# A change to a kernel

A Trainium2 kernel in Tile. Each change is traced through the code before it is run; then its result is given, and at the end why.

## The inputs

The reference program's inputs, by name, type and shape:

~~~text
x: float32 [8, 256, 256]
ctx_1024: float32 [8, 256, 256]
mask_BxS2_bk0: bool [8, 256]
g_xattn: float32 [2]
g_ffn: float32 [2]
L0_xattn_Wq: float32 [256, 256]
L0_xattn_bq: float32 [256]
L0_xattn_Wk: float32 [256, 256]
L0_xattn_bk: float32 [256]
L0_xattn_Wv: float32 [256, 256]
L0_xattn_bv: float32 [256]
L0_xattn_Wp: float32 [256, 256]
L0_xattn_bp: float32 [256]
L0_ffn_router_w: float32 [8, 256]
L0_ffn_router_b: float32 [8]
L0_ffn_W: float32 [8, 256, 512]
L0_ffn_V: float32 [8, 256, 512]
L0_ffn_W_out: float32 [8, 512, 256]
L1_xattn_W_Q: float32 [256, 256]
L1_xattn_b_Q: float32 [256]
L1_xattn_W_K: float32 [256, 256]
L1_xattn_b_K: float32 [256]
L1_xattn_W_V: float32 [256, 256]
L1_xattn_b_V: float32 [256]
L1_xattn_W_O: float32 [256, 256]
L1_xattn_b_O: float32 [256]
L1_ffn_gate_w: float32 [16, 256]
L1_ffn_Wg: float32 [16, 1024, 256]
L1_ffn_Wu: float32 [16, 1024, 256]
L1_ffn_Wd: float32 [16, 256, 1024]
L1_ffn_Sg: float32 [512, 256]
L1_ffn_Su: float32 [512, 256]
L1_ffn_Sd: float32 [256, 512]
~~~

## The kernel

This version passes the check below. Parts that the changes do not touch are left out, as marked.

~~~python
from contextlib import ExitStack, nullcontext
import numpy as np
import concourse.bacc as bacc
import concourse.bass as bass
import concourse.tile as tile
from concourse import mybir
from concourse._compat import with_exitstack
from concourse.bass_utils import run_bass_kernel_spmd
from concourse.masks import make_identity
F32 = mybir.dt.float32
BF16 = mybir.dt.bfloat16
I32 = mybir.dt.int32
# ... lines 13 to 16 left out
PSUM = bass.MemoryType.PSUM
DRAM = bass.MemoryType.DRAM
P = 128
B = 8
S = 256
D = 256
H = 16
HD = 16
N = B * S
NT = N // P
# ... lines 27 to 34 left out
class Net:
    def __init__(self, tc, consts):
# ... lines 37 to 41 left out
        self.ones = consts.tile([P, P], BF16, name="ones")
        nc.gpsimd.memset(self.ones, 1.0)
        self.before = consts.tile([P, P], BF16, name="before")
        nc.gpsimd.affine_select(
            out=self.before, in_=self.ones, pattern=[[1, P]], compare_op=ALU.is_gt, fill=0.0,
            base=0, channel_multiplier=-1,
        )
        self.x = consts.tile([P, NT, D], F32, name="x")
# ... lines 50 to 52 left out
        nc.vector.tensor_scalar(self.cols, count, -float(P), None, ALU.add)
        self.tile_no = consts.tile([P, NT], BF16, name="tile_no")
        nc.vector.tensor_copy(self.tile_no, count[:, 0:NT])
        row = self.x[:, 1, 0:NT].bitcast(I32)
        self.row_no = consts.tile([P, NT], BF16, name="row_no")
        nc.gpsimd.iota(row, pattern=[[0, NT]], base=0, channel_multiplier=1)
        nc.vector.tensor_copy(self.row_no, row)
    def copy(self, out, in_):
        self.flip ^= 1
        if self.flip:
# ... lines 63 to 76 stand in the diff
        u = pool.tile([P, n], F32, name=f"{name}_u", bufs=bufs)
        nc.vector.tensor_scalar(a, mv[:, :, 1], EPS, None, ALU.add)
# ... lines 79 to 87 stand in the diff
        for k, t in enumerate(pair):
            last = self.nc.vector.tensor_scalar(
                xn[:, k, :], self.x[:, t, :], mv[:, i + k, 0:1], r[:, i + k : i + k + 1],
                ALU.subtract, ALU.mult,
            )
        return last
    def turn(self, xn, psum, tag, out, copy):
        ps = psum.tile([P, 2, 2, P], F32, name="ln_ps", tag=tag)
        for k in range(2):
            for kc in range(2):
                self.nc.tensor.transpose(ps[:, kc, k, :], xn[:, k, kc * P : (kc + 1) * P], self.ident)
        copy(out, ps.rearrange("p k i q -> p k (i q)"))
    def norm_pair(self, stats, i, pair, xn, psum, tag, out, copy):
        last = self.normed(stats, i, pair, xn)
        self.turn(xn, psum, tag, out, copy)
        return last
    def attend(
        self, n, psum, find_maxima, place_maxima, weigh, values_of, normalise, extra, first=0
    ):
        with self.tc.manual_schedule(engines={mybir.EngineType.PE}):
            for s in range(n + 4):
                if first <= s < n:
                    find_maxima(s)
# ... lines 111 to 120 stand in the diff
                    normalise((s - 5) // 2)
    def weighted(self, work, oT, widen, out):
        nc = self.nc
        den = work.tile([P, 16], F32, name="den")
        nc.vector.reciprocal(den, oT.rearrange("p a b d -> p (a b) d")[:, :, HD])
        o = work.tile([P, 8, 2, HD], F32, name="o_in")
        widen.tensor_tensor(
            o.rearrange("p b a d -> p a b d"), oT[:, :, :, 0:HD],
            den.rearrange("p (a b) -> p a b", a=2).unsqueeze(3).to_broadcast([P, 2, 8, HD]), ALU.mult,
        )
        nc.vector.transpose(out, o.rearrange("p b a d -> p (b a d)"))
    def unordered(self, put, group, puts):
        self.tc.declare_no_dep(put.ins, group=group, reason="other rows")
        self.tc.add_to_no_dep_group(group, put.ins)
        self.wait_for(put, puts)
    def wait_for(self, dma, puts):
        for name in puts:
            self.tc.add_manual_dep(
                dma.ins, name,
                mybir.DependencyInfo(mybir.DependencyClass.Sync, mybir.DependencyReason.DATA),
            )
    def prefix(self, psum, mask, n, tag="a", last=True):
        ps = psum.tile([P, NT, n], F32, name="prefix", tag=tag)
        self.nc.tensor.matmul(ps, self.before, mask, start=True, stop=False)
        for t in range(NT - 1):
            left = NT - 1 - t
            self.nc.tensor.matmul(
                ps[:, t + 1 :, :], self.ones, mask[:, t : t + 1, :].to_broadcast([P, left, n]),
                start=False, stop=last and t == NT - 2,
            )
        return ps
def attention0(net, ctxT, w, tanh_g, load_gates, router, kept, ps_s, kv1):
    tc, nc, x = net.tc, net.nc, net.x
    with ExitStack() as es:
        big = es.enter_context(tc.tile_pool(name="a0_big", bufs=1))
        qT = [kept[0], big.tile([P, S * HD], F32, name="qT")]
        kT = [kept[1], big.tile([P, S * HD], F32, name="kT")]
        v = [t.rearrange("p (k j d) -> p k j d", j=4, d=32) for t in kept[2:]]
        gb = big.tile([P, D], F32, name="gb")
# ... lines 160 to 163 left out
        pp = proj.enter_context(
            tc.tile_pool(name="a0_proj", bufs=1, side="right", reuse_waits="tile")
        )
        wq = pp.tile([P, 2, HD // 2, 32], F32, name="wq")
        wk = pp.tile([P, 2, HD // 2, 32], F32, name="wk")
        wv = pp.tile([P, 2, HD // 2, 32], F32, name="wv")
        bias = pp.tile([P, 34], F32, name="bias")
        xnT = pp.tile([P, 2, N], F32, name="xnT")
        def halves(ap):
            return ap.rearrange("p k (j b s) -> p k j b s", b=2, s=S)
        def load_ctx(bb, kc):
            nc.sync.dma_start(
                halves(ctxT)[:, kc, :, bb, :], halves(w["ctxT"])[:, kc, :, bb, :]
            )
        def load_x(bb):
            rows = lambda a: a.rearrange("p (j b t) d -> p j b t d", b=2, t=2)[:, :, bb, :, :]
            for j in range(4):
                nc.sync.dma_start(
                    rows(x)[:, j], rows(w["x"].rearrange("(t p) d -> p t d", p=P))[:, j]
                )
        nc.sync.dma_start(wv, w["wv0"])
        load_ctx(0, 0)
        load_ctx(0, 1)
# ... lines 187 to 197 stand in the diff
        nc.vector.tensor_copy(ident, net.ident)
        later = big.tile([P, P], BF16, name="later")
        causal = pp.tile([P, P], F32, name="causal")
        nc.gpsimd.memset(causal, 0.0)
        nc.gpsimd.affine_select(
# ... lines 203 to 206 left out
        def project(wt, src, bb, bias, put):
            for c in range(wt.shape[2]):
                ps = ps_s.tile([P, S], F32, name="proj", tag="s")
                for kc in range(2):
                    for j in range(4):
                        b = 2 * j + bb
                        nc.tensor.matmul(
                            ps[32 * j : 32 * j + 32, :], wt[:, kc, c, :],
                            src[:, kc, b * S : (b + 1) * S], start=kc == 0, stop=kc == 1,
                        )
                put(
                    c, ps, lambda out: nc.scalar.activation(
# ... lines 219 to 235 stand in the diff
            dst = kT[bb].rearrange("p (t c two) -> p t c two", c=HD // 2, two=2)
            lates = {}
            def put(c, ps, copy):
                nc.scalar.activation(
                    dst[:, :, c, 0], ps, AF.Identity, bias=bias[:, 16 + c : 17 + c],
                    scale=bias[:, 32:33],
                )
# ... lines 243 to 254 stand in the diff
                    kT[bb][HD + 1 + i : P : 32, :], w["parity"][i : i + 1, :].partition_broadcast(4)
                )
        def queries(bb):
# ... lines 258 to 264 stand in the diff
            for k0 in range(0, 32, 4):
                ps = ps_s.tile([P, 4, P], F32, name="vtr", tag="s")
                for k in range(4):
                    nc.tensor.transpose(
                        ps[:, k, :], vT[:, (k0 + k) * P : (k0 + k + 1) * P], net.ident
                    )
                net.copy(
# ... lines 272 to 293 stand in the diff
            return pairs
        def turn_norm(pairs):
            for t, xn in pairs:
                net.turn(xn, ps_s, "s", xnT[:, :, t * P : (t + 2) * P], net.copy)
        def find_maxima(u):
            bb, at = u // H, u % H * S
            m = maxima[u // 2 % 2]
            sc = [ps_s.tile([P, 3, P], F32, name="sc", tag="s") for _ in range(4)]
            for lo, n, q0 in ((0, 1, 0), (1, 2, P)):
                for j in range(4):
                    rows = slice(32 * j, 32 * j + 32)
                    nc.tensor.matmul(
                        sc[j][:, lo : lo + n, :], qT[bb][rows, at + q0 : at + q0 + P],
                        kT[bb][rows, at : at + n * P], start=lo == 0, stop=False,
                    )
            for j in range(4):
                nc.tensor.matmul(
                    sc[j][:, 0:3:2, :], ident, later.unsqueeze(1).to_broadcast([P, 2, P]),
                    start=False, stop=True,
                )
            for j in range(4):
                nc.vector.tensor_reduce(
                    m[:, :, 32 * j + HD + 1 + u % 2], sc[j], AX.X, ALU.max, negate=True
                )
        with tc.manual_schedule(engines={mybir.EngineType.PE}):
            ps = ps_s.tile([P, 4, P], F32, name="idle", tag="s")
# ... lines 320 to 337 stand in the diff
        one = es.enter_context(
            tc.tile_pool(name="a0_one", bufs=1, side="right", reuse_waits="tile")
        )
        work = es.enter_context(
            tc.tile_pool(name="a0_work", bufs=2, side="right", reuse_waits="tile")
        )
        wp = one.tile([P, HD // 2, D], F32, name="wp")
        nc.sync.dma_start(wp, w["wp0"])
        oT = [one.tile([P, S * HD // 2], F32, name="oT") for bb in range(2)]
        pTs, oAs = {}, {}
        def place_maxima(g, ps):
# ... lines 349 to 359 stand in the diff
            for lo, n, k0 in ((0, 2, 0), (2, 1, P)):
                for j in range(4):
                    rows = slice(32 * j, 32 * j + 32)
                    nc.tensor.matmul(
                        sc[j][:, lo : lo + n, :], kT[bb][rows, at + k0 : at + k0 + P],
                        qT[bb][rows, at + k0 : at + S], start=True, stop=True,
                    )
            pTs[u] = []
            for j in range(4):
                p = work.tile([P, 3, P], F32, name="pT", bufs=9)
                nc.scalar.activation(p, sc[j], AF.Exp, scale=SCALE)
# ... lines 371 to 374 left out
                pTs[u].append(p)
        def values_of(u, o_ps):
            bb, h = u // H, u % H
            pT = pTs.pop(u)
            for kt, (lo, hi) in enumerate(((0, 2), (2, 3))):
                for j in range(4):
                    nc.tensor.matmul(
                        o_ps[32 * j : 32 * j + 32, kt * P :], v[bb][:, 2 * h + kt, j, :],
                        pT[j][:, lo:hi, :], start=kt == 0, stop=kt == 1,
# ... lines 384 to 390 stand in the diff
        def normalise(g):
            bb, at = g // 8, 2 * g % H * S // 2
            oA = oAs.pop(g)
            turned = work.tile([P, 2, 8, 32], F32, name="o_turned", tag="2k", bufs=5)
            nc.vector.transpose(
                turned.rearrange("p a b d -> p (a b d)"), oA.rearrange("p a u k -> p (a u k)")
            )
            net.weighted(work, turned, nc.vector, oT[bb][:, at : at + S])
        def project_out(k):
            bb, tt = divmod(k, 2)
            oT3 = oT[bb].rearrange("p (t c) -> p t c", c=HD // 2)
            ys = [ps_s.tile([P, D], F32, name="y", tag="s") for _ in range(4)]
            for c in range(HD // 2):
                for j in range(4):
                    rows = slice(32 * j, 32 * j + 32)
                    nc.tensor.matmul(
                        ys[j], oT3[rows, tt * P : (tt + 1) * P, c], wp[rows, c, :],
                        start=c == 0, stop=c == HD // 2 - 1,
                    )
            for j in range(4):
                t = 4 * j + k
                if k == 3 or j < 2:
                    nc.vector.scalar_tensor_tensor(
                        x[:, t, :], ys[j], tanh_g, x[:, t, :], ALU.mult, ALU.add
                    )
                else:
                    y = work.tile([P, D], F32, name="y_sb")
                    nc.scalar.activation(y, ys[j], AF.Identity, scale=tanh_g)
                    nc.gpsimd.tensor_tensor(x[:, t, :], x[:, t, :], y, ALU.add)
            router.keep_x(k)
# ... lines 421 to 441 stand in the diff
            2 * H, ps_s, find_maxima, place_maxima, weigh, values_of, normalise, extra, first=2
        )
        with tc.manual_schedule(engines={mybir.EngineType.PE}):
            kv1.fill("vv")
            router.choose(slice(0, 3))
            project_out(3)
            stats[3] = net.norm_stats(work, range(3, NT, 4), 2)
# ... lines 449 to 452 left out
            for args in waiting:
# ... lines 454 to 456 left out
class Router:
    def __init__(self, net, w, consts, dram, tanh_g):
        self.net, self.tanh_g, nc = net, tanh_g, net.nc
# ... lines 460 to 466 left out
        shape = [P, NT, E0]
        self.lg = consts.tile(shape, F32, name="lg")
        self.top = [consts.tile(shape, BF16, name=f"top{k}") for k in range(2)]
        self.sel = consts.tile(shape, BF16, name="sel")
        self.best = [consts.tile([P, NT], F32, name=f"best{k}") for k in range(2)]
        self.wgt = consts.tile(shape, F32, name="wgt")
        nc.gpsimd.memset(self.wgt, 0.0)
        self.key = consts.tile(shape, BF16, name="key")
        self.rest = consts.tile(shape, F32, name="rest")
        self.first = consts.tile([P, NT], BF16, name="first")
# ... lines 477 to 484 left out
        self.tok = consts.tile([P, NT, 2], BF16, name="tok")
        nc.vector.tensor_copy(self.tok[:, :, 0], net.tile_no)
        nc.vector.tensor_scalar(self.tok[:, :, 1], net.row_no, 1.0, None, ALU.add)
    def load(self):
        nc = self.net.nc
        for dst, src in self.loads:
            nc.sync.dma_start(dst, src)
# ... lines 492 to 499 left out
        self.puts = [put.ins.name]
    def keep_x(self, k):
        put = self.net.nc.sync.dma_start(self.sum_rows[:, k:NT:4, :], self.net.x[:, k:NT:4, :])
        self.puts.append(put.ins.name)
    def take_x(self):
        for b in range(B):
# ... lines 506 to 508 left out
    def norm(self, stats, i, pair, pool, psum, tag):
        xn = pool.tile([P, 2, D], F32, name="r_xn", tag="2k", bufs=5)
        xnT = pool.tile([P, 2, 2 * P], F32, name="r_xnT", tag="2k", bufs=5)
        self.net.norm_pair(stats, i, pair, xn, psum, tag, xnT, self.net.nc.scalar.copy)
        both = slice(pair[0], pair[1] + 1, pair[1] - pair[0])
        self.net.nc.sync.dma_start(self.rows[:, both, 0:D], xn)
        return both, xnT, psum, tag
    def logits(self, both, xnT, psum, tag):
        nc = self.net.nc
        ps = psum.tile([P, 2, E0], F32, name="lg_ps", tag=tag)
# ... lines 519 to 527 left out
    def choose(self, quarters):
# ... lines 529 to 533 left out
        shape = part(self.lg).shape
# ... lines 535 to 561 left out
    def place(self, one, work, kv1, psum):
        net, nc = self.net, self.net.nc
        self.work, self.found = work, None
        shape = [P, NT, E0]
        R0 = CAP0 // P
        with net.tc.manual_schedule(engines={mybir.EngineType.PE}):
# ... lines 568 to 599 left out
        net, work, nc = self.net, self.work, self.net.nc
# ... lines 601 to 607 left out
        ps = psum.tile([P, R0, 2], F32, name="idp", tag=tag)
# ... lines 609 to 615 left out
        self.found = nc.vector.scalar_tensor_tensor(
            ids, idf[:, :, 0], float(P), idf[:, :, 1], ALU.mult, ALU.add
        )
# ... lines 619 to 628 left out
    def add(self, e, ids, ys):
# ... lines 630 to 639 left out
class Kv1:
    def __init__(self, net, ctxT, w, kT, v, pool, psum, dram):
        self.net, self.ctxT, self.kT, self.v, self.psum, self.tag = net, ctxT, kT, v, psum, "s"
# ... lines 643 to 647 left out
        self.mask = pool.tile([P, 512], F32, name="mask32")
# ... lines 649 to 657 left out
        for dst, src in self.loads:
# ... lines 659 to 669 left out
        ps = self.psum.tile([P, 512], F32, name="kproj", tag=self.tag)
# ... lines 671 to 681 left out
    def values(self, t):
        nc = self.net.nc
        ps = self.psum.tile([P, D], F32, name="vproj", tag=self.tag)
        for kc in range(2):
            nc.tensor.matmul(
                ps, self.ctxT[:, kc, t * P : (t + 1) * P], self.wv[:, kc, :],
                start=kc == 0, stop=kc == 1,
            )
        nc.scalar.copy(
            self.v[t // 8][:, t % 8, :, 0:HD], ps.rearrange("p (h d) -> p h d", d=HD)
        )
def ffn0(net, w, router, work, nexts, kv1, meanwhile):
    tc, nc = net.tc, net.nc
    with ExitStack() as es:
        pool = lambda name: es.enter_context(
            tc.tile_pool(name=name, bufs=2, space=PSUM, reuse_waits="tile")
        )
        ps_a, ps_h, ps_y = pool("f0_ps_a"), pool("f0_ps_h"), pool("f0_ps_y")
        for e in range(E0):
# ... lines 701 to 708 left out
            for kc in range(2):
# ... lines 710 to 714 left out
                net.copy(rT[:, kc, :], ps.rearrange("p r q -> p (r q)"))
# ... lines 716 to 728 left out
            for r in range(CAP0 // P):
# ... lines 730 to 735 left out
                y = work.tile([P, D], F32, name="y", bufs=4)
                weighed = nc.vector.tensor_scalar(
                    y, ps, rows[:, r, D + e : D + e + 1], router.tanh_g, ALU.mult, ALU.mult
                )
                ys.append(y)
            router.add(e, ids, ys)
            if e + 2 < E0:
                nexts.append(router.find_tokens(e + 2, ps_a, "a"))
            if e < 2:
                with tc.issue_after(weighed.ins):
                    meanwhile(ps_a, "a")
        kv1.psum, kv1.tag = ps_a, "a"
        with tc.issue_after(product.ins):
            kv1.fill("k" * 16 + "v" * NT)
def biases1(net, w, tanh_g, one, psum, tag):
# ... lines 751 to 753 left out
    gb = one.tile([P, D], F32, name="gb1")
    nc.sync.dma_start(bq, w["bq1"])
    nc.sync.dma_start(wo, w["wo1"])
    nc.sync.dma_start(gb, w["bo1"].partition_broadcast(P))
# ... lines 758 to 764 left out
    nc.sync.dma_start(mask8, w["mask"].rearrange("a b -> (a b)").partition_broadcast(P))
    nc.sync.dma_start(which, w["which"])
    some = one.tile([P, B], F32, name="some")
    scale = one.tile([P, 2, B], F32, name="q_scale")
    keep = one.tile([P, 2, B], F32, name="some_rows")
    bqs = one.tile([P, B, 2, 2], F32, name="bqs")
    nc.vector.tensor_reduce(some, mask8.rearrange("p (b k) -> p b k", b=B), AX.X, ALU.min)
    nc.vector.tensor_scalar(some, some, -1.0, 1.0, ALU.mult, ALU.add)
    bq2 = bq.rearrange("p (i two) -> p i two", two=2)
    for k in range(2):
        nc.vector.tensor_scalar(scale[:, k, :], some, which[:, k : k + 1], None, ALU.mult)
        nc.vector.tensor_scalar(keep[:, k, :], some, which[:, 2 + k : 3 + k], None, ALU.max)
        nc.vector.tensor_tensor(
            bqs[:, :, :, k], bq2[:, :, k].unsqueeze(1).to_broadcast([P, B, 2]),
            keep[:, k, :].unsqueeze(2).to_broadcast([P, B, 2]), ALU.mult,
        )
    ps = psum.tile([P, D], F32, name="gb_ps", tag=tag)
    for kc in range(2):
        nc.tensor.matmul(ps, wide[:, kc, :], wo[:, kc, :], start=kc == 0, stop=kc == 1)
    nc.vector.tensor_tensor(gb, gb, ps, ALU.add)
    nc.vector.tensor_scalar(gb, gb, tanh_g, None, ALU.mult)
    yield wo, gb, scale, bqs
def attention1(net, w, tanh_g, kT, v, biases, router, last, ps_s):
    tc, nc, x = net.tc, net.nc, net.x
    with ExitStack() as es:
        pool = lambda name, bufs, **kw: es.enter_context(
            tc.tile_pool(name=name, bufs=bufs, reuse_waits="tile", **kw)
        )
        one = pool("a1_one", 1)
        work = pool("a1_work", 2)
        wq = one.tile([P, 2, 2, P], F32, name="wq1")
        nc.sync.dma_start(wq, w["wq1"])
        wo, gb, scale, bqs = biases
        maxima = [one.tile([P, 2, P], F32, name=f"maxima{i}") for i in range(2)]
# ... lines 799 to 805 stand in the diff
            for i, b in enumerate(batches):
                stats[b] = found, 2 * i
        def normalise_x(b):
            t = 2 * b
            found, i = stats.pop(b)
            xnTs[b] = work.tile([P, 2, S], F32, name="xnT1")
            last = net.norm_pair(
                found, i, (t, t + 1), work.tile([P, 2, D], F32, name="xn1"), ps_s,
                "s", xnTs[b], nc.scalar.copy,
            )
            for k in range(2):
                nc.gpsimd.tensor_tensor(x[:, t + k, :], x[:, t + k, :], gb, ALU.add)
            return last
        def project(b, i):
            if i == 0:
                qTs[b] = work.tile([P, 4, S], F32, name="qT1")
            ps = ps_s.tile([P, S], F32, name="qproj", tag="s")
            for kc in range(2):
                nc.tensor.matmul(
                    ps, wq[:, kc, i, :], xnTs[b][:, kc, :], start=kc == 0, stop=kc == 1
                )
            late = work.tile([P, S], F32, name="q_late")
            for k, out in enumerate((qTs[b][:, 2 * i, :], late)):
                nc.scalar.activation(
                    out, ps, AF.Identity, bias=bqs[:, b, i, k : k + 1],
                    scale=scale[:, k, b : b + 1],
                )
            nc.vector.stream_shuffle(
                qTs[b][:, 2 * i + 1, :], late, list(range(16, 32)) + [0] + [1] * 15
            )
        def find_maxima(u):
            b, ch = divmod(u, 4)
            q, k = qTs[b], kT[ch // 2][:, ch % 2, b * S : (b + 1) * S]
            m = maxima[u // 2 % 2]
            sc = [ps_s.tile([P, 2, S], F32, name="sc1", tag="s") for _ in range(4)]
            for qt in range(2):
                for r in range(4):
                    rows = slice(32 * r, 32 * r + 32)
                    nc.tensor.matmul(
                        sc[r][:, qt, :], q[rows, ch, qt * P : (qt + 1) * P],
                        k[rows, :], start=True, stop=True,
                    )
            for r in range(4):
# ... lines 849 to 857 stand in the diff
                        project(0, 1)
                elif ch == 1:
                    normalise_x(b + 1)
                else:
# ... lines 862 to 872 stand in the diff
            sc = [ps_s.tile([P, 2, S], F32, name="scT1", tag="s") for _ in range(4)]
            for kt in range(2):
                for r in range(4):
                    rows = slice(32 * r, 32 * r + 32)
                    nc.tensor.matmul(
# ... lines 878 to 881 left out
            for r in range(4):
                p = work.tile([P, 2, S], F32, name="pT1", bufs=11)
                nc.scalar.activation(p, sc[r], AF.Exp, scale=SCALE)
                pTs[u].append(p)
        def values_of(u, o_ps):
            b, ch = u // 4, u % 4
            pT = pTs.pop(u)
            for kt in range(2):
                for r in range(4):
                    nc.tensor.matmul(
                        o_ps[32 * r : 32 * r + 32, :], v[b // 4][:, 2 * b % 8 + kt, 4 * ch + r, :],
                        pT[r][:, kt, :], start=kt == 0, stop=kt == 1,
# ... lines 894 to 900 stand in the diff
            turned = work.tile([P, 2, 8, 32], F32, name="o1_turned")
            nc.vector.transpose(
                turned.rearrange("p a b d -> p (a b d)"), oA.rearrange("p a q -> p (a q)")
            )
            oTs[b, i] = work.tile([P, S], F32, name="oT1", bufs=4)
            net.weighted(work, turned, nc.gpsimd, oTs[b, i])
        def project_out(b):
            y = ps_s.tile([P, 2, D], F32, name="y1", tag="s")
            for qt in range(2):
                for i in range(2):
                    nc.tensor.matmul(
                        y[:, qt, :], oTs[b, i][:, qt * P : (qt + 1) * P], wo[:, i, :],
                        start=i == 0, stop=i == 1,
                    )
            nc.vector.scalar_tensor_tensor(
                x[:, 2 * b : 2 * b + 2, :], y, tanh_g, x[:, 2 * b : 2 * b + 2, :],
                ALU.mult, ALU.add,
            )
        router.take_x()
        with tc.manual_schedule(engines={mybir.EngineType.PE}):
            find_stats((0,))
# ... lines 922 to 951 stand in the diff
            last.score((B - 2, B - 1), ps_s)
            last.fill(3)
class Last:
    def __init__(self, net, w, dram, one, few, xnT, tanh_g, out):
        self.net, self.w, self.one, self.few = net, w, one, few
        self.tanh_g, self.out = tanh_g, out
# ... lines 958 to 967 left out
        self.scores = one.tile([P, NT, E1], F32, name="scores")
        self.table = dram.tile([N, ROW], F32, name="table")
        diff = few.tile([P, P], I32, name="diff", bufs=1)
        self.same = one.tile([P, P], BF16, name="same")
        nc.gpsimd.iota(diff, pattern=[[1, P]], base=P, channel_multiplier=-1)
        nc.vector.tensor_scalar(diff, diff, E1 - 1, None, ALU.bitwise_and)
        nc.vector.tensor_scalar(self.same, diff, 0.0, None, ALU.is_equal)
        self.ident = one.tile([P, P], BF16, name="ident1")
        nc.vector.tensor_copy(self.ident, net.ident)
# ... lines 977 to 985 stand in the diff
            self.st[0], 2 * (b - self.st[1]), (2 * b, 2 * b + 1), self.rows[b][:, :, 0:D], psum, "s",
            self.xnT[:, :, b * S : (b + 1) * S], self.net.nc.scalar.copy,
        )
        if self.shared is None:
            self.shared = self.share(psum)
    def score(self, batches, psum):
        nc, few = self.net.nc, self.few
        t0, n = 2 * batches[0], 2 * len(batches)
        shape = [P, n, E1]
        lg = psum.tile(shape, F32, name="lg1", tag="s")
        for i in range(n):
            t = t0 + i
            for kc in range(2):
                nc.tensor.matmul(
                    lg[:, i, :], self.xnT[:, kc, t * P : (t + 1) * P], self.wg[:, kc, :],
                    start=kc == 0, stop=kc == 1,
                )
        s = self.scores[:, t0 : t0 + n, :]
        top = few.tile([P, n], F32, name="top1")
        nc.vector.tensor_reduce(top, lg, AX.X, ALU.max)
        nc.vector.tensor_tensor(s, lg, top.unsqueeze(2).to_broadcast(shape), ALU.subtract)
        nc.scalar.activation(s, s, AF.Exp)
        nc.vector.tensor_reduce(top, s, AX.X, ALU.add)
        nc.vector.reciprocal(top, top)
        nc.vector.tensor_tensor(s, s, top.unsqueeze(2).to_broadcast(shape), ALU.mult)
        table = self.table.rearrange("(t p) c -> p t c", p=P)
        for i, b in enumerate(batches):
            rows = self.rows.pop(b)
            nc.gpsimd.tensor_copy(rows[:, :, D:ROW], s[:, 2 * i : 2 * i + 2, :])
            nc.sync.dma_start(table[:, 2 * b : 2 * b + 2, :], rows)
    def share(self, psum):
        nc, few, x = self.net.nc, self.few, self.net.x
        out = self.out.rearrange("(t p) d -> p t d", p=P)
        for blk in range(N // 512):
            hT = few.tile([P, FS // P, 512], F32, name="shT")
            for f in range(FS // P):
                g = psum.tile([P, 512], F32, name="sg_ps", tag="s")
                u = psum.tile([P, 512], F32, name="su_ps", tag="s")
                for dst, wt in ((g, self.sg), (u, self.su)):
                    for kc in range(2):
                        nc.tensor.matmul(
                            dst, wt[:, kc, f * P : (f + 1) * P],
# ... lines 1028 to 1030 left out
                        if kc == 1 and dst is u:
                            act = few.tile([P, 512], F32, name="sact")
# ... lines 1033 to 1035 left out
            for i in range(4):
                t = 4 * blk + i
                y = psum.tile([P, D], F32, name="sy", tag="s")
                for f in range(FS // P):
# ... lines 1040 to 1043 left out
                    if f == 3:
                        o = few.tile([P, D], F32, name="so", bufs=4)
                        nc.vector.scalar_tensor_tensor(
                            o, y, self.tanh_g, x[:, t, :], ALU.mult, ALU.add
                        )
                        put = nc.sync.dma_start(out[:, t, :], o)
                        self.puts.append(put.ins.name)
                    if f % 2:
                        yield
    def fill(self, n):
        for _ in range(n):
            next(self.shared, None)
    def choose(self, one, psum):
        self.list = one
        with self.net.tc.manual_schedule(engines={mybir.EngineType.PE}):
# ... lines 1059 to 1062 left out
            self.nexts.append(self.find_tokens(1, psum, "s"))
            self.fill(96)
    def find_places(self, one, psum):
        net, few, same = self.net, self.few, self.same
        nc = net.nc
        sT = one.tile([P, 2, P], F32, name="sT")
        ps = psum.tile([P, 2, P], F32, name="sT_ps", tag="s")
# ... lines 1070 to 1109 left out
        ps = psum.tile([P, 2, 2, P], F32, name="m_ps", tag="s")
# ... lines 1111 to 1114 left out
        ps = ps.rearrange("p k h (t e) -> p k (h t) e", e=E1)
# ... lines 1116 to 1118 left out
        both = [P, NT, 2 * E1]
        ps = net.prefix(psum, sel.rearrange("p t k e -> p t (k e)"), 2 * E1, "s", last=False)
# ... lines 1121 to 1130 left out
        shape = [P, NT, E1]
# ... lines 1132 to 1147 left out
    def find_tokens(self, e, psum, tag):
        net, few = self.net, self.list
# ... lines 1150 to 1155 left out
        ps = psum.tile([P, 2, 2], F32, name="idp1", tag=tag)
# ... lines 1157 to 1173 left out
    def experts(self):
        net, w, out = self.net, self.w, self.out
        tc, nc = net.tc, net.nc
        with ExitStack() as es:
            pool = lambda name, **kw: es.enter_context(
                tc.tile_pool(name=name, bufs=2, reuse_waits="tile", **kw)
# ... lines 1180 to 1238 left out
def network(ctx, tc, w, out):
    nc = tc.nc
    consts = ctx.enter_context(tc.tile_pool(name="consts", bufs=1))
    dram = ctx.enter_context(tc.tile_pool(name="dram", bufs=1, space=DRAM))
    net = Net(tc, consts)
    tanh_g = consts.tile([P, 2, 2], F32, name="tanh_g")
# ... lines 1245 to 1249 left out
    values = ExitStack()
    with ExitStack() as right, ExitStack() as left:
        pool = lambda es, name, bufs=1, **kw: es.enter_context(
            tc.tile_pool(name=name, bufs=bufs, reuse_waits="tile", **kw)
# ... lines 1254 to 1260 left out
        with ExitStack() as psum:
            ps_s = pool(psum, "a0_ps_s", 8, space=PSUM)
# ... lines 1263 to 1273 left out
    one, few = pool(ctx, "f1_one", side="right"), pool(ctx, "f1_few", 2, side="right")
    last = Last(net, w, dram, one, few, k1[0], tanh_g[:, 1, 1:2], out)
    with ExitStack() as psum:
        ps_s = pool(psum, "a1_ps_s", 8, space=PSUM)
# ... lines 1278 to 1362 left out
~~~

## The check

Each version is built for the chip and then run in the instruction-level simulator with its race detector on. The run must end, and the outputs must be finite and agree with the reference within bounds. A version can fail by a data race, a semaphore race, a deadlock, NaN or inf, wrong values, a read of memory that it has not written, or a refusal by the build. The simulator fills memory that was never written with NaN and refuses most reads of bytes that still belong to an earlier tile. Tile gives a tile its slot at its first write; tiles of one tag take their slots in the order in which the code first writes them, while other ready work may be reordered; a deadlock over slots is found when the kernel is built.

## Change 1, to the kernel above

~~~diff
--- before.py
+++ after.py
@@ -63,14 +63,18 @@
             self.nc.scalar.copy(out, in_)
         else:
             self.nc.vector.tensor_copy(out, in_)
-    def norm_stats(self, pool, tiles, bufs, name="ln"):
-        nc, x = self.nc, self.x
-        n = len(tiles)
-        mv = pool.tile([P, n, 2], F32, name=f"{name}_mv", bufs=bufs)
-        for i, t in enumerate(tiles):
+    def norm_stats(self, pool, tiles, bufs, name="ln", steps=None):
+        mv = pool.tile([P, len(tiles), 2], F32, name=f"{name}_mv", bufs=bufs)
+        self.moments(pool, mv, 0, tiles)
+        return self.inverse(pool, mv, bufs, name, steps)
+    def moments(self, pool, mv, i, tiles):
+        for k, t in enumerate(tiles):
             st = pool.tile([P, 6], F32, name="ln_st", bufs=3)
-            nc.vector.bn_stats(st, x[:, t, :])
-            nc.vector.bn_aggr(mv[:, i, :], st)
+            self.nc.vector.bn_stats(st, self.x[:, t, :])
+            self.nc.vector.bn_aggr(mv[:, i + k, :], st)
+    def inverse(self, pool, mv, bufs, name="ln", steps=None):
+        nc = self.nc
+        n = mv.shape[1]
         a = pool.tile([P, n], F32, name=f"{name}_a", bufs=bufs)
         h = pool.tile([P, n], I32, name=f"{name}_h", bufs=bufs)
         r = pool.tile([P, n], F32, name=f"{name}_r", bufs=bufs)
@@ -79,9 +83,15 @@
         nc.vector.tensor_scalar(h, a.bitcast(I32), 1, None, ALU.logical_shift_right)
         nc.vector.tensor_scalar(r.bitcast(I32), h, -1.0, float(0x5F3759DF), ALU.mult, ALU.add)
         for _ in range(3):
-            nc.vector.scalar_tensor_tensor(u, r, -0.5, r, ALU.mult, ALU.mult)
-            nc.vector.tensor_tensor(u, u, a, ALU.mult)
-            nc.vector.scalar_tensor_tensor(r, u, 1.5, r, ALU.add, ALU.mult)
+            if steps is None:
+                nc.vector.scalar_tensor_tensor(u, r, -0.5, r, ALU.mult, ALU.mult)
+                nc.vector.tensor_tensor(u, u, a, ALU.mult)
+                nc.vector.scalar_tensor_tensor(r, u, 1.5, r, ALU.add, ALU.mult)
+            else:
+                steps.tensor_tensor(u, r, r, ALU.mult)
+                steps.tensor_tensor(u, u, a, ALU.mult)
+                steps.tensor_scalar(u, u, -0.5, 1.5, ALU.mult, ALU.add)
+                steps.tensor_tensor(r, r, u, ALU.mult)
         return mv, r
     def normed(self, stats, i, pair, xn):
         mv, r = stats
@@ -111,10 +121,13 @@
                 extra(s)
                 if s >= 2:
                     ps = psum.tile([P, 2, S], F32, name="o_ps", tag="s")
+                group = f"bank{id(psum)}.{s}"
                 if 0 <= s - 4 < n:
-                    values_of(s - 4, ps[:, 0, :])
+                    copy = values_of(s - 4, ps[:, 0, :])
+                    self.tc.add_to_no_dep_group(group, copy.ins)
                 if s % 2 == 0 and 0 <= s - 2 < n:
-                    place_maxima(s // 2 - 1, ps[:, 1, :])
+                    for turn in place_maxima(s // 2 - 1, ps[:, 1, :]):
+                        self.tc.declare_no_dep(turn.ins, group=group, reason="the other half")
                 if 0 <= s - 3 < n:
                     weigh(s - 3)
                 if s % 2 == 1 and 0 <= s - 5 < n:
@@ -187,11 +200,11 @@
         nc.sync.dma_start(bias, w["b0"])
         nc.sync.dma_start(wk, w["wk0"])
         load_x(0)
+        load_ctx(1, 0)
+        load_ctx(1, 1)
         load_gates()
         nc.sync.dma_start(gb, w["bp0"].partition_broadcast(P))
         nc.sync.dma_start(wq, w["wq0"])
-        load_ctx(1, 0)
-        load_ctx(1, 1)
         load_x(1)
         router.load()
         ident = big.tile([P, P], BF16, name="ident16")
@@ -219,17 +232,19 @@
                         out, ps, AF.Identity, bias=bias[:, c : c + 1]
                     ),
                 )
-        shuffles = []
-        def shuffle(out, in_, mask):
-            shuffles.append(nc.vector.stream_shuffle(out, in_, mask).ins)
+        moves = []
+        def move(n=2):
+            for _ in range(n):
+                last = nc.vector.stream_shuffle(*moves.pop(0))
+            return last
         def project_pairs(wt, src, bb, bias, dst):
             dst = dst.rearrange("p (t c two) -> p t c two", c=HD // 2, two=2)
             def put(c, ps, copy):
                 copy(dst[:, :, c, 0])
                 if c % 4 == 3:
                     four = dst[:, :, c - 3 : c + 1, :]
-                    shuffle(
-                        four[:, :, :, 1], four[:, :, :, 0], [16 + i % 16 for i in range(32)]
+                    moves.append(
+                        (four[:, :, :, 1], four[:, :, :, 0], [16 + i % 16 for i in range(32)])
                     )
             project(wt, src, bb, bias, put)
         def keys(bb):
@@ -243,12 +258,20 @@
                 if c % 4 == 0:
                     lates[c // 4] = pp.tile([P, S, 4], F32, name="k_late", bufs=2)
                 late = lates[c // 4]
-                nc.vector.tensor_scalar(
-                    late[:, :, c % 4], ps, bias[:, 33:34], bias[:, 24 + c : 25 + c],
-                    ALU.mult, ALU.add,
-                )
+                if c < 4:
+                    nc.vector.tensor_scalar(
+                        late[:, :, c % 4], ps, bias[:, 33:34], bias[:, 24 + c : 25 + c],
+                        ALU.mult, ALU.add,
+                    )
+                else:
+                    nc.scalar.activation(
+                        late[:, :, c % 4], ps, AF.Identity, bias=bias[:, 24 + c : 25 + c],
+                        scale=bias[:, 33:34],
+                    )
                 if c % 4 == 3:
-                    shuffle(dst[:, :, c - 3 : c + 1, 1], late, list(range(16, 32)) + [0] * 16)
+                    moves.append(
+                        (dst[:, :, c - 3 : c + 1, 1], late, list(range(16, 32)) + [0] * 16)
+                    )
             project(wk, ctxT, bb, bias[:, 16:32], put)
             for i in range(2):
                 nc.sync.dma_start(
@@ -258,7 +281,7 @@
             project_pairs(wq, xnT, bb, bias[:, 8:16], qT[bb])
         vTs = {}
         def values(bb):
-            vTs[bb] = pp.tile([P, S * HD], F32, name="vT")
+            vTs[bb] = pp.tile([P, S * HD], F32, name="vT") if bb == 0 else qT[1]
             project_pairs(wv, ctxT, bb, bias[:, 0:8], vTs[bb])
         def turn_values(bb):
             vT = vTs[bb]
@@ -272,22 +295,29 @@
                     v[bb][:, k0 : k0 + 4, :, :].rearrange("p k j d -> p k (j d)"), ps
                 )
             nc.gpsimd.memset(v[bb][:, :, :, HD : HD + 1], 1.0)
-        def norm(bb):
+        def norm(bb, moved):
             tiles = [4 * j + 2 * bb + i for j in range(4) for i in range(2)]
-            with tc.issue_after(shuffles[-2 if bb == 0 else -1]):
-                mv, r = net.norm_stats(pp, tiles, 1)
+            with tc.issue_after(moved.ins):
+                mv, r = net.norm_stats(pp, tiles, 1, steps=nc.gpsimd)
                 less = pp.tile([P, 8], F32, name="less")
-                nc.vector.scalar_tensor_tensor(less, mv[:, :, 0], -1.0, r, ALU.mult, ALU.mult)
-                if bb == 0:
-                    nc.vector.tensor_scalar(gb, gb, tanh_g, None, ALU.mult)
+                nc.gpsimd.tensor_tensor(less, mv[:, :, 0], r, ALU.mult)
+                nc.gpsimd.tensor_scalar(less, less, -1.0, None, ALU.mult)
+            if bb == 0:
+                nc.gpsimd.tensor_scalar(gb, gb, tanh_g, None, ALU.mult)
             pairs = []
             for i in range(0, 8, 2):
                 xn = pp.tile([P, 2, D], F32, name="xn", bufs=4)
                 for k in range(2):
-                    nc.scalar.activation(
-                        xn[:, k, :], x[:, tiles[i + k], :], AF.Identity,
-                        bias=less[:, i + k : i + k + 1], scale=r[:, i + k : i + k + 1],
-                    )
+                    if i % 4 == 0:
+                        nc.scalar.activation(
+                            xn[:, k, :], x[:, tiles[i + k], :], AF.Identity,
+                            bias=less[:, i + k : i + k + 1], scale=r[:, i + k : i + k + 1],
+                        )
+                    else:
+                        nc.gpsimd.tensor_scalar(
+                            xn[:, k, :], x[:, tiles[i + k], :], mv[:, i + k, 0:1],
+                            r[:, i + k : i + k + 1], ALU.subtract, ALU.mult,
+                        )
                 pairs.append((tiles[i], xn))
             for t in tiles:
                 nc.gpsimd.tensor_tensor(x[:, t, :], x[:, t, :], gb, ALU.add)
@@ -320,18 +350,22 @@
             for k in range(24):
                 nc.tensor.transpose(ps[:, k % 4, :], net.ident, net.ident)
             values(0)
-            pairs = norm(0)
+            moved = move()
             keys(0)
+            pairs = norm(0, moved)
+            values(1)
             turn_values(0)
             turn_norm(pairs)
-            pairs = norm(1)
+            moved = move(4)
             queries(0)
-            values(1)
+            pairs = norm(1, moved)
+            move()
             keys(1)
             turn_values(1)
             turn_norm(pairs)
             find_maxima(0)
             find_maxima(1)
+            move()
             queries(1)
         kv1.load()
         proj.close()
@@ -349,11 +383,14 @@
             m, bb, at = maxima[g % 2], g // 8, 2 * g % H * S
             both = m.rearrange("p b (j d) -> p b j d", d=32)[:, :, :, HD + 1 : HD + 3]
             nc.vector.tensor_tensor(both[:, 1, :, :], both[:, 1, :, :], both[:, 2, :, :], ALU.min)
-            for qt in range(2):
+            turns = [
                 nc.tensor.transpose(ps[:, qt * P : (qt + 1) * P], m[:, qt, :], net.ident)
+                for qt in range(2)
+            ]
             q = qT[bb][:, at : at + 2 * S].rearrange("p (u q) -> p u q", u=2)
             both = ps.unsqueeze(1).to_broadcast([P, 2, S])
             nc.vector.tensor_tensor(q, q, both, ALU.add)
+            return turns
         def weigh(u):
             bb, at = u // H, u % H * S
             sc = [ps_s.tile([P, 3, P], F32, name="scT", tag="s") for _ in range(4)]
@@ -384,7 +421,7 @@
                     )
             if u % 2 == 0:
                 oAs[u // 2] = work.tile([P, 2, 2, P], F32, name="oA", tag="2k", bufs=5)
-            nc.scalar.copy(
+            return nc.scalar.copy(
                 oAs[u // 2][:, :, u % 2, :].rearrange("p i k -> p k i"),
                 o_ps.rearrange("p (k i) -> p k i", i=2),
             )
@@ -421,21 +458,27 @@
         def norm_tiles(k, half):
             i, t = 2 * half, 8 * half + k
             waiting.append(router.norm(stats[k], i, (t, t + 4), work, ps_s, "s"))
-        waiting, stats = [], {}
+        waiting, stats, mvs = [], {}, {}
         def extra(s):
             if s % 8 == 5 and s > 8:
                 project_out(s // 8 - 1)
             k, i = divmod(s - 14, 8)
             if 0 <= k < 3:
                 if i == 0:
-                    stats[k] = net.norm_stats(work, range(k, NT, 4), 2)
-                elif i == 2:
+                    mvs[k] = work.tile([P, 4, 2], F32, name="r_mv")
+                if i < 2:
+                    net.moments(work, mvs[k], 2 * i, (k + 8 * i, k + 8 * i + 4))
+                if i == 1:
+                    stats[k] = net.inverse(work, mvs.pop(k), 2, steps=nc.gpsimd)
+                elif i == 3:
                     norm_tiles(k, 0)
-                elif i == 3:
+                elif i == 4:
                     router.logits(*waiting.pop())
                     norm_tiles(k, 1)
-                elif i == 4:
+                elif i == 5:
                     router.logits(*waiting.pop())
+            if s in (4, 6):
+                move(1)
             if s > 2 * H:
                 kv1.fill("v")
         net.attend(
@@ -799,7 +842,7 @@
         for m in maxima:
             nc.gpsimd.memset(m, 0.0)
         qTs, pTs, oAs, oTs = {}, {}, {}, {}
-        stats, xnTs = {}, {}
+        stats, mvs, xnTs = {}, {}, {}
         def find_stats(batches):
             tiles = range(2 * batches[0], 2 * batches[-1] + 2)
             found = net.norm_stats(work, tiles, 1, f"ln{batches[0]}")
@@ -849,9 +892,19 @@
                 found = nc.vector.tensor_reduce(
                     m[:, :, 32 * r + HD + 1 + u % 2], sc[r], AX.X, ALU.max, negate=True
                 )
-            if u == 5:
+            pair, i = divmod(u - 4, 8)
+            batches = range(2 * pair + 3, min(2 * pair + 5, B))
+            if batches and u > 3 and i < 3:
                 with tc.issue_after(found.ins):
-                    find_stats(range(4, B))
+                    if i == 0:
+                        mvs[pair] = work.tile([P, 2 * len(batches), 2], F32, name="x_mv")
+                    if i < len(batches):
+                        t = 2 * batches[i]
+                        net.moments(work, mvs[pair], 2 * i, (t, t + 1))
+                    if i == 2:
+                        found = net.inverse(work, mvs.pop(pair), 2, "x_ln", nc.gpsimd)
+                        for k, other in enumerate(batches):
+                            stats[other] = found, 2 * k
             if b + 1 < B:
                 if ch == 0:
                     if b == 0:
@@ -862,11 +915,14 @@
                     project(b + 1, ch - 2)
         def place_maxima(g, ps):
             m = maxima[g % 2]
-            for qt in range(2):
+            turns = [
                 nc.tensor.transpose(ps[:, qt * P : (qt + 1) * P], m[:, qt, :], net.ident)
+                for qt in range(2)
+            ]
             q = qTs[g // 2][:, 2 * g % 4 : 2 * g % 4 + 2, :]
             both = ps.unsqueeze(1).to_broadcast([P, 2, S])
             nc.vector.tensor_tensor(q, q, both, ALU.add)
+            return turns
         def weigh(u):
             b, ch = divmod(u, 4)
             q, k = qTs[b], kT[ch // 2][:, ch % 2, b * S : (b + 1) * S]
@@ -894,7 +950,7 @@
                     )
             if u % 2 == 0:
                 oAs[u // 2] = work.tile([P, 2, S], F32, name="oA1", bufs=2)
-            nc.scalar.copy(oAs[u // 2][:, u % 2, :], o_ps)
+            return nc.scalar.copy(oAs[u // 2][:, u % 2, :], o_ps)
         def normalise(g):
             b, i = divmod(g, 2)
             oA = oAs.pop(g)
@@ -922,30 +978,26 @@
             first = normalise_x(0)
             project(0, 0)
             with tc.issue_after(first.ins):
-                find_stats((1, 2, 3))
+                find_stats((1, 2))
         def extra(s):
             b, i = divmod(s - 9, 4)
             if b >= 0:
                 if i == 0:
+                    if b > 0 and b % 2 == 0:
+                        last.score((b - 2, b - 1), ps_s)
                     project_out(b)
-                    if b == B - 2:
-                        last.stats((b,))
-                    elif b % 2:
-                        last.stats((b - 1, b))
-                elif i == 2 and b == B - 2:
+                    last.moments(b)
+                elif i == 2 and (b % 2 or b == B - 2):
+                    last.norm(b - b % 2, ps_s)
+                elif i == 3 and b % 2:
                     last.norm(b, ps_s)
-                elif i > 0 and b % 2:
-                    if i < 3:
-                        last.norm(b - 2 + i, ps_s)
-                    else:
-                        last.score((b - 1, b), ps_s)
             if s > 4 * B + 2:
                 last.fill(3)
         net.attend(4 * B, ps_s, find_maxima, place_maxima, weigh, values_of, normalise, extra)
         with tc.manual_schedule(engines={mybir.EngineType.PE}):
             last.fill(6)
             project_out(B - 1)
-            last.stats((B - 1,))
+            last.moments(B - 1)
             last.fill(6)
             last.norm(B - 1, ps_s)
             last.fill(2)
@@ -977,9 +1029,16 @@
         self.rows = {}
         self.shared = None
         self.puts = []
-    def stats(self, batches):
-        tiles = range(2 * batches[0], 2 * batches[-1] + 2)
-        self.st = self.net.norm_stats(self.few, tiles, 2), batches[0]
+    def moments(self, b):
+        net, few = self.net, self.few
+        alone = b >= B - 2
+        first = b if alone else b - b % 2
+        if b == first:
+            self.mv = few.tile([P, 2 if alone else 4, 2], F32, name="y_mv")
+        net.moments(few, self.mv, 2 * (b - first), (2 * b, 2 * b + 1))
+        if alone or b % 2:
+            steps = net.nc.gpsimd if b < B - 1 else None
+            self.st = net.inverse(few, self.mv, 2, steps=steps), first
     def norm(self, b, psum):
         self.rows[b] = self.few.tile([P, 2, ROW], F32, name="xn3")
         self.net.norm_pair(
~~~

### Trace

1. The hunks in order.
- `norm_stats` is split into `moments` and `inverse`. `steps` selects an engine for the Newton steps on SBUF tiles a, u, r.
- `attend`: the half-bank copy joins the no-dep group `bank{id}.{s}`, and the transposes from `place_maxima` are declared no-dep against it. The tile is `o_ps` [P,2,S] F32, tag "s".
- The context loads move before `load_gates`.
- Shuffles become queued `moves`, issued by `move(n)`.
- `keys`: late chunks 4 to 7 go to ScalarE, and the late shuffle is queued.
- `values(1)` borrows `qT[1]`.
- `norm(bb, moved)`: GpSimd takes the steps, `less`, gb and half of xn.
- The prologue is reordered. `place_maxima` returns its transposes, and `values_of` returns its copy.
- `extra` splits the moments over two steps and issues two late moves.
- attention1: statistics come in pairs (tag x_mv), with the same turns and copy returns. `Last` gains `moments` with y_mv, and its norm and score steps shift.

2. Newton steps. The old form is u = -0.5·r·r, u·a, r = (u+1.5)·r. The new form is u = r·r, u·a, then -0.5·u+1.5, and r·u. The two agree algebraically. All operands are SBUF, so GpSimd may touch them. `a` is still written by `nc.vector.tensor_scalar(a, mv[:, :, 1], EPS, ...)` before use.

3. Does the `o_ps` no-dep leave two engines in one bank? A tile [P,2,S] F32 takes 2·256·4 = 2048 bytes, exactly one bank. ps[:,0,:] is bytes 0 to 1023 and ps[:,1,:] is 1024 to 2047.
- s=2: there is no `values_of`. `place_maxima(0)` writes the second half, and the group holds no copy yet.
- s=4: `values_of(0)` puts matmuls on PE into half 0, then `nc.scalar.copy(...)` reads half 0 on ScalarE over 128 partitions. `place_maxima(1)` then issues two PE transposes into half 1 over 128 partitions. The copy was added to the group, and each transpose is declared no-dep with that group.

4. Does another edge order that pair? The transposes read `m`, whose last writer is the DVE min. That depends on the maxima reductions and not on the ScalarE copy. PE queue order places them after the value matmuls, which is just what releases the copy. `weigh(1)` follows, so it cannot hold them back. `tensor_tensor(q, q, both)` on DVE comes after the transposes and keeps its own dependencies; it does not order copy against transpose. The printed lines leave ScalarE reading and PE writing the same bank and all four quadrants with no order. The Trainium skill's PSUM page says exactly this pairing collides even at disjoint columns, and that nothing arbitrates. Disjoint bytes are no defence.

5. How often? It repeats at s=4, 6, ..., 32 in attention0 (n=32). attention1 has the same form with n = 4·B = 32. The bits themselves are not the trouble: value matmuls precede the transposes in PE order, so no open accumulation is cut.

6. Queue of moves. values(0) adds 2 and `move()` pops them. keys(0) adds 2 and values(1) adds 2; `move(4)` pops all four. queries(0) adds 2, popped by the `move()` before keys(1). keys(1) adds 2, popped before queries(1). queries(1) adds 2, popped at s=4 and s=6. The list never underruns. queries(1) reaches `find_maxima` only at u=16, after both moves.

7. Is `qT[1]` safe as vT? Its values(1) shuffles are in `move(4)`, `turn_values(1)` reads it next, and queries(1) writes afterwards. Tile orders the write after those reads. `k_late` has bufs=2: the two tiles from keys(0) are read in `move(4)` before keys(1) first writes its own. The keys(1) pair is read before `proj.close()`.

8. Does deferring the key shuffle alter the final bytes of kT? `keys` ends with the DMA to `kT[bb][HD + 1 + i : P : 32, :]`, which is rows 17 and 18 of each group of 32, all columns. Formerly the shuffle into `dst[:, :, c - 3 : c + 1, 1]` was traced before that DMA, and parity won. Now keys(0) queues its shuffles, issues the DMAs, and `move(4)` shuffles later. Tile keeps that write-after-write order, so the shuffle wins at odd columns.

9. What lands there? The mask `list(range(16, 32)) + [0] * 16` gives destination rows 16 to 31 the value of late row 0. Rows 17 and 18 thus become equal at every odd column. The maxima sit at `HD + 1 + u % 2`, both heads of a group receive both rows in `place_maxima`, and only the parity rows can tell heads apart. With 17 equal to 18 at odd keys, their scores get a different shift from even keys of the same query, so softmax weights change. keys(1) repeats it with the `move()` before queries(1). This gives finite wrong values on every schedule.

10. Statistics in attention1. Batches (1,2) come first; u=4 to 6 gives (3,4), u=12 to 14 gives (5,6), and u=20 to 22 gives (7) alone. For the last pair i=1 does nothing and i=2 finishes. `normalise_x(3)` is called at u=9, after u=6, and `normalise_x(7)` at u=25, after 22. Each statistic exists before use.

11. `Last.moments`: b=0,1 share four columns, and so on up to 4,5; 6 and 7 stand alone. norm(0) comes at b=1 i=2 and norm(1) at i=3, while `self.st` is (…,0). score(0,1) comes at b=2 i=0. norm(6) at b=6 uses index 0. These close.

12. Attention0 moments: k=0 starts at s=14 with tiles (0,8+4... ) read as (k+8i, k+8i+4), giving 0,4 then 8,12. `project_out(0)` is at s=13. In order.

13. Weighing. Two faults stand: the bank shared by the ScalarE copy and PE transposes from s=4, and the clobbered parity rows. The second shows only when outputs are compared. The first is an unordered pair that a race detector covering bank conflicts should meet while the run is under way. The forecast is a data race on the `o_ps` bank, with wrong values the alternative if only byte overlap is examined.

Verdict before the run: it fails with a data race (chance of passing: 4 in 100).

### Result

The version failed with a data race.

~~~text
PsumBankConflict: PSUM bank conflict (core 0): Activation READ(o_ps_1160) and the earlier PE WRITE(o_ps_1160) both use PSUM bank 1, partitions 0-31, and nothing orders them: the earlier instruction is PE instruction #604 and engine Activation is only synchronized with PE instructions through #602.
Prior Instruction I-1173 :  PE Matmult wait:S[DVE_49]>=99 out=[dt.float32@o_ps_1160_set+384:[[512, 128], [1, 128]]] in=[dt.float32@ident_60_set:[[128, 128], [1, 128]], dt.float32@maxima1_142_set+128:[[384, 128], [1, 128]]] start_tensor_calc=True stop_tensor_calc=True is_transpose=True tile_size=(128, 128) tile_position=(0, 0)  update:S[PE_49]++1
Current Instruction I-1170 : ACT TensorCopy wait:S[PE_49]>=582 out=[dt.float32@oA_1169_set:[[512, 128], [1, 128], [256, 2]]] in=[dt.float32@o_ps_1160_set:[[512, 128], [1, 256]]]  update:S[Activation_49]++1
~~~

## Trying a fix

Steps 3 and 4 found it: PE #604 is a transpose from `maxima1` into the upper half of `o_ps_1160`; the Activation copy into `oA_1169` knows PE only through #602. The declared exemption must go. Steps 8 and 9 found the second fault, parity DMAs preceding queued shuffles.

~~~diff
--- before.py
+++ after.py
@@ -122,11 +122,8 @@
                 if s >= 2:
                     ps = psum.tile([P, 2, S], F32, name="o_ps", tag="s")
-                group = f"bank{id(psum)}.{s}"
                 if 0 <= s - 4 < n:
-                    copy = values_of(s - 4, ps[:, 0, :])
-                    self.tc.add_to_no_dep_group(group, copy.ins)
+                    values_of(s - 4, ps[:, 0, :])
                 if s % 2 == 0 and 0 <= s - 2 < n:
-                    for turn in place_maxima(s // 2 - 1, ps[:, 1, :]):
-                        self.tc.declare_no_dep(turn.ins, group=group, reason="the other half")
+                    place_maxima(s // 2 - 1, ps[:, 1, :])
                 if 0 <= s - 3 < n:
                     weigh(s - 3)
@@ -274,4 +271,5 @@
                     )
             project(wk, ctxT, bb, bias[:, 16:32], put)
+        def mark_parity(bb):
             for i in range(2):
                 nc.sync.dma_start(
@@ -358,4 +356,5 @@
             turn_norm(pairs)
             moved = move(4)
+            mark_parity(0)
             queries(0)
             pairs = norm(1, moved)
@@ -367,4 +366,5 @@
             find_maxima(1)
             move()
+            mark_parity(1)
             queries(1)
         kv1.load()
~~~

Without the exemption, each transpose waits for the half-bank copy, in both attentions. That edge existed before the change, so a slot deadlock is unlikely. The parity DMAs now follow `move(4)` and the `move()` that empties the keys(1) pair, so rows 17 and 18 keep parity before any reader of that `kT` half. Queue counts and tile sizes stay as they were. The risk is a later fault in the reordered prologue or statistics. Chance of passing: 80 in 100.

The patched version passed the check.

The run confirms that the build and the race detector accept the restored order and that outputs stay within bounds; it was not run on a chip. The bank fault is cured, and the exempted overlap of copy and transposes is given up. "each transpose waits for the half-bank copy" is false at s=2, where no `values_of` runs. The parity hunk was not tested alone, so its need is unproven. The returned handles are left unused.

## Why change 1 failed

The deciding rule is the Trainium skill's PSUM page: two engines must be kept apart by bank and quadrant, not by address. It reports TensorE writes against ScalarE reads at disjoint columns raising `PSUM_COLLISION`, with wrong read data. A chip could be harmed too, where the copy and a transpose run at the same time (not run). In the passing kernel `attend` shared the tile without the declaration, so Tile's same-bank serialization stood.

The trace in hindsight. The forecast was right, decided by steps 3 and 4; the message confirms the s=4 pair. Step 4's "whose last writer is the DVE min" is false for the first transpose: the min writes only `both[:, 1, :, :]`, while `qt` 0 reads `m[:, 0, :]`, last written by `tensor_reduce`. The conclusion stands.

Step 8 is right: the delayed shuffle follows the parity DMA and overwrites rows 17 and 18 at odd columns. In the patched version `mark_parity(0)` follows `move(4)` and `mark_parity(1)` follows the later `move()`, so parity is written last again. Step 9's "finite wrong values on every schedule" rests on the unprinted contents of `w["parity"]` and the bias. No run had the bank order restored and the DMAs still early, so the results leave it open. Step 10's "Batches (1,2) come first" is false: `find_stats((0,))` and `normalise_x(0)` stand before `find_stats((1, 2))`. Its conclusion holds, and the counts in steps 5, 6, 10, 11 and 12 recount correctly.

To carry over. When a change declares two accesses on different engines independent because they use different halves of a PSUM tile, compute the bank and quadrants of each; disjoint columns of one bank still need an order where the accesses share a quadrant. When a write is deferred, look for a later write to the same rows that used to win.
